# A change to a kernel

A Trainium2 kernel in raw Bass. Each change is traced through the code before it is run; then its result is given, and at the end why.

## The inputs

The reference program's inputs, by name, type and shape:

~~~text
x: float32 [2, 512, 512]
ctx_2048: float32 [2, 1024, 512]
mask_BxS2_bk0: bool [2, 1024]
mask_BxS2_ff1: float32 [2, 1024]
L0_attn_Wq: float32 [512, 512]
L0_attn_Wk: float32 [512, 512]
L0_attn_Wv: float32 [512, 512]
L0_attn_Wo: float32 [512, 512]
L0_ffn_gate_weight: float32 [16, 512]
L0_ffn_e_score_correction_bias: float32 [16]
L0_ffn_gate_proj: float32 [16, 352, 512]
L0_ffn_up_proj: float32 [16, 352, 512]
L0_ffn_down_proj: float32 [16, 512, 352]
L0_ffn_shared_gate_w: float32 [704, 512]
L0_ffn_shared_up_w: float32 [704, 512]
L0_ffn_shared_down_w: float32 [512, 704]
L1_attn_w_in: float32 [3072, 512]
L1_attn_w_out: float32 [512, 2048]
L1_attn_rms_w: float32 [512]
L1_xattn_Wq: float32 [512, 512]
L1_xattn_bq: float32 [512]
L1_xattn_Wk: float32 [512, 512]
L1_xattn_bk: float32 [512]
L1_xattn_Wv: float32 [512, 512]
L1_xattn_bv: float32 [512]
L1_xattn_Wqf: float32 [64, 32]
L1_xattn_Wkf: float32 [64, 32]
L1_xattn_Wo: float32 [512, 512]
L1_xattn_bo: float32 [512]
L1_ffn_w_shared1: float32 [512, 352]
L1_ffn_w_shared2: float32 [352, 512]
L1_ffn_w1: float32 [8, 512, 352]
L1_ffn_w2: float32 [8, 352, 512]
L1_ffn_w_router: float32 [512, 8]
~~~

## The kernel

This version passes the check below. Parts that the changes do not touch are left out, as marked.

~~~python
from contextlib import ExitStack
import concourse.bass as bass
from concourse import mybir
F32 = mybir.dt.float32
F32R = mybir.dt.float32r
BF16 = mybir.dt.bfloat16
I32 = mybir.dt.int32
U8 = mybir.dt.uint8
ALU = mybir.AluOpType
ACT = mybir.ActivationFunctionType
AX = mybir.AxisListType
P = 128
B, T, D = 2, 512, 512
NTOK = B * T
NT = NTOK // P
# ... lines 16 to 25 left out
class Signal:
    def __init__(self, sem):
        self.sem, self.value, self.by, self.planned, self.raised = sem, {}, {}, 0, {}
    def plan(self, key, by=1):
        assert key not in self.value, key
        self.planned += by
        self.value[key], self.by[key] = self.planned, by
    def after(self, *key):
        return self.sem, self.value[key]
    def up(self, *key):
        step = 16 if self.by[key] >= 16 else 1
        self.raised[key] = self.raised.get(key, 0) + step
        assert self.raised[key] <= self.by[key], key
        return self.sem, step
class Chain:
    def __init__(self, sem):
        self.sem, self.n = sem, 0
    def up(self):
        self.n += 1
        return self.sem, 1
    def now(self):
        return self.sem, self.n
# ... lines 48 to 285 left out
class Attention:
# ... lines 287 to 293 left out
    def __init__(self, k, name, w_qkv, w_out, heads, qtiles, hd, rotary=None, rms=None):
# ... lines 295 to 312 left out
        self.top, self.total, self.inv = (sb(x, [self.SLOTS, 4]) for x in ("top", "total", "inv"))
# ... lines 314 to 370 left out
    def plan(self):
        k, N = self.k, self.name
        sig = lambda x: k.event(x, "a")
        self.s_w = [sig("w0"), sig("w1")]
        self.s_cs = sig("cs")
        self.s_turn = [sig("turn0"), sig("turn1")]
        self.s_stack = [[sig(f"stack{s}{part}") for part in range(2)] for s in range(2)]
        self.s_proj, self.s_vt, self.s_s, self.s_tp, self.s_av, self.s_out = map(sig, (
            "proj", "vt", "s", "tp", "av", "out"))
        self.s_whi, self.s_hi, self.s_vev, self.s_vhi, self.s_ex, self.s_phi, self.s_ohi, self.s_rhi = map(
            sig, ("whi", "hi", "vev", "vhi", "ex", "phi", "ohi", "rhi"))
        self.s_lo, self.s_vlo, self.s_mx, self.s_inv, self.s_plo, self.s_x, self.s_olo, self.s_p1, self.s_p3 = map(
            sig, ("lo", "vlo", "mx", "inv", "plo", "x", "olo", "p1", "p3"))
        self.s_zero, self.s_wlo, self.s_p2, self.s_nrm = map(sig, ("zero", "wlo", "p2", "nrm"))
# ... lines 385 to 402 left out
        for m in self.loops:
# ... lines 404 to 406 left out
            for x in self.fill(m):
# ... lines 408 to 435 left out
                elif x[0] == "T":
# ... lines 437 to 462 left out
        up, dn = slice(0, hd), slice(hd, P)
# ... lines 464 to 470 left out
    def sp(self, entry):
        e, N = self.k.sp, self.name
# ... lines 473 to 482 left out
        for m in self.loops:
# ... lines 484 to 493 left out
            elif 2 <= m < 2 + len(self.k.clearings):
# ... lines 495 to 501 left out
        for to, of in self.moves(*x)[half]:
# ... lines 503 to 518 left out
        e, N = self.k.pool, self.name
# ... lines 520 to 557 left out
        e, N = self.k.pool, self.name
# ... lines 559 to 561 left out
    def act(self, entry):
        e, N = self.k.act, self.name
# ... lines 564 to 566 left out
        for m in self.loops:
# ... lines 568 to 575 left out
            if 0 <= m < self.M:
                sl = m % self.SLOTS
                for ci, chunk in enumerate(self.CHUNKS):
                    e.wait_ge(*self.s_mx.after(N, m, chunk[-1][0]))
                    for i, off in chunk:
                        E = self.E[sl][:, self.E_AT[i]:self.E_AT[i] + P * (i + 1)]
                        x = e.activation(E, E, ACT.Exp, scale=-1.0, bias=self.top[:, sl, i:i + 1],
# ... lines 583 to 603 left out
        e, N = self.k.act, self.name
# ... lines 605 to 613 left out
        e, N = self.k.act, self.name
# ... lines 615 to 620 left out
        e, N = self.k.act, self.name
# ... lines 622 to 648 left out
    def dve(self, entry, loaded=None):
        e, N, X = self.k.dve, self.name, self.k.X
# ... lines 651 to 660 left out
        for m in self.loops:
            if m == self.M and self.rotary is None:
                e.wait_ge(*self.k.s_cleared.after())
            if 0 <= m < self.M:
                sl = m % self.SLOTS
                for ci, chunk in enumerate(self.CHUNKS):
                    bank = self.k.bank[self.score_bank[m, ci]]
                    e.wait_ge(*self.s_s.after(N, m, ci))
                    for i, off in chunk:
                        w = P * (i + 1)
                        e.tensor_tensor_reduce(self.E[sl][:, self.E_AT[i]:self.E_AT[i] + w], self.causal[:, T - w:T],
                                               bank[:, off:off + w], -1.0, HUGE, ALU.add, ALU.min,
                                               self.top[:, sl, i:i + 1]).then_inc(*self.s_mx.up(N, m, i))
# ... lines 674 to 701 left out
        e, N, s = self.k.dve, self.name, self.slot[x]
# ... lines 703 to 708 left out
    def _dve_fill(self, m):
        e, N, X = self.k.dve, self.name, self.k.X
        for x in self.fill(m):
# ... lines 712 to 720 left out
            elif x[0] == "T":
# ... lines 722 to 727 left out
            else:
# ... lines 729 to 732 left out
                elif g == 0 and self.norm.rms is not None:
# ... lines 734 to 739 left out
        e, N = self.k.pe, self.name
# ... lines 741 to 758 left out
    def _pe_fill(self, m, emptied):
        e, N, Q = self.k.pe, self.name, self.qtiles
        y = lambda kk, a: (self.k.YH[:, kk, a], self.k.YL[:, kk, a])
        for x in self.fill(m):
# ... lines 763 to 775 left out
            elif x[0] == "T":
# ... lines 777 to 799 left out
        e, N = self.k.pe, self.name
# ... lines 801 to 823 left out
        e, N, sl = self.k.pe, self.name, m % self.SLOTS
# ... lines 825 to 839 left out
        e, N = self.k.pe, self.name
# ... lines 841 to 861 left out
class Memory:
    HALF = CT // 2
    def __init__(self, k, ctxT, ctx_rows, mask):
        self.k, self.ctxT, self.rows, self.mask = k, ctxT, ctx_rows, mask
# ... lines 866 to 875 left out
        self.top, self.total = sb("top", [NT, 2]), sb("total", [NT, 2])
        self.nb, self.inv = sb("nb", [NT]), sb("inv", [NT])
        self.norm = Norm(k, "m", lambda nm, shape: sb(f"n_{nm}", shape), banks=list(range(NT)))
        sig = lambda x: k.event(x, "m")
        self.s_mask, self.s_c0, self.s_c1, self.s_r = map(sig, ("mask", "c0", "c1", "r"))
        self.s_ones, self.s_mf, self.s_mb, self.s_clo_pool, self.s_rlo_pool = map(
            sig, ("ones", "mf", "mb", "clo_pool", "rlo_pool"))
        self.s_valid, self.s_clo_dve, self.s_rlo_dve = map(sig, ("valid", "clo_dve", "rlo"))
        self.s_chi, self.s_rhi, self.s_phi, self.s_ex = map(sig, ("chi", "rhi", "phi", "ex"))
        self.s_s, self.s_tp, self.s_out = map(sig, ("s", "tp", "out"))
        self.s_nb, self.s_plo, self.s_x = map(sig, ("nb", "plo", "x"))
# ... lines 887 to 910 left out
    def sp(self, entry):
# ... lines 912 to 916 left out
        for b in range(B):
# ... lines 918 to 924 left out
            e.dma_start(self.rraw[:, :, :], self.rows[b]).then_inc(*self.s_r.up(b))
# ... lines 926 to 1002 left out
    def dve(self, entry):
# ... lines 1004 to 1014 left out
        for n in range(NT + 2):
# ... lines 1016 to 1019 left out
            elif n < NT:
# ... lines 1021 to 1033 left out
    def _dve_top(self, n):
        e, d, nb = self.k.dve, self.k.d, self.nb[:, n:n + 1]
        for h in range(2):
            e.wait_ge(*self.s_s.after(n, h))
            e.tensor_reduce(self.top[:, n, h:h + 1], self.k.bank[(2 * n + h) % 4][:, :], AX.X, ALU.max).then_inc(*d.up())
        e.wait_ge(*d.now())
        e.tensor_reduce(nb, self.top[:, n, :], AX.X, ALU.max, negate=True).then_inc(*d.up())
# ... lines 1041 to 1119 left out
            if bk in emptied:
                e.wait_ge(*emptied[bk])
            product(e, self.k.bank[bk][:, :], [(self.k.YH[:, kk, ts], self.k.YL[:, kk, ts]) for kk in range(KD)],
                    [(self.CH[:, kk, a], self.CL[:, kk, a]) for kk in range(KD)], last=False)
            if i % TT == 0 and h == 0:
                e.wait_ge(*self.s_mb.after(b))
            e.matmul(self.k.bank[bk][:, :], self.ones[:, :], self.mb[:, b, a], start=False, stop=True).then_inc(
                *self.s_s.up(i, h))
            emptied[bk] = self.s_ex.after(i, h)
    def end(self):
        self.scope.close()
        return self.s_x.after(NT - 1)
class Mixture:
    XB, OB, UB, DB = 3, 2, 3, 3
    def __init__(self, k, name, w_up, w_down, routed, shared, gated, router, bias, top):
        self.k, self.name, self.w_up, self.w_down = k, name, w_up, w_down
        self.R, self.shared, self.gated, self.router, self.bias, self.top = routed, shared, gated, router, bias, top
        self.NR = (top * NTOK + routed * (P - 1)) // P
        self.scope = s = ExitStack()
        sb = lambda nm, shape, dt=F32: k.sb(f"{name}_{nm}", shape, dt, s)
        self.sb = sb
        R, cols = routed, INNER * (2 if gated else 1)
        self.cols = cols
        self.uraw, self.draw = sb("uraw", [KD, cols]), sb("draw", [3, D])
        self.UH, self.UL = sb("UH", [self.UB, KD, cols], F32R), sb("UL", [self.UB, KD, cols], F32R)
        self.DH, self.DL = sb("DH", [self.DB, 3, D], F32R), sb("DL", [self.DB, 3, D], F32R)
        self.rows = [sb(f"row{i}", [D])[:, :] for i in range(NT)]
        raw = self.uraw[:, :, :].rearrange("p k n -> p (k n)")
        spare = [raw[:, a:a + D] for a in range(0, KD * cols - D + 1, D)] + [self.draw[:, c, :] for c in range(3)]
        self.back = [self.rows, spare + [sb(f"back{i}", [D])[:, :] for i in range(len(spare), NT)]]
        xb, ob = sb("xb", [self.XB * D]), sb("ob", [self.OB * D])
        self.xb, self.ob = ([x[:, i * D:(i + 1) * D] for i in range(n)] for x, n in ((xb, self.XB), (ob, self.OB)))
        self.scratch, self.taken = {"early": xb, "late": ob}, {"early": 0, "late": 0}
        self.XH, self.XL = sb("XH", [KD, P], F32R), sb("XL", [KD, P], F32R)
        self.gate = sb("gate", [INNER])
        self.HH, self.HL = sb("HH", [3, P], F32R), sb("HL", [3, P], F32R)
        self.rw, self.RH, self.RL = sb("rw", [KD, R]), sb("rh", [KD, R], F32R), sb("rl", [KD, R], F32R)
        self.bs, self.sc, self.den = sb("bs", [R]), sb("sc", [NT, R]), sb("den", [NT])
        self.chosen = sb("chosen", [NT + 1, R], BF16)
        self.idx = sb("idx", [top, NT], mybir.dt.uint32)
        self.wj = sb("wj", [top, NT])
        self.owner, self.ends = sb("owner", [64], mybir.dt.int32), sb("ends", [R + 2], mybir.dt.int32)
        self.norm = Norm(k, name, lambda nm, shape: sb(f"n_{nm}", shape), self.rows)
        self.steps = [("shared", 0, i) for i in range(NT)] + [("routed", None, i) for i in range(self.NR)] + [
            ("shared", x, i) for x in range(1, shared) for i in range(NT)]
        self.first, self.last = NT, NT + self.NR - 1
        self.groups = 4 if bias is not None else 1
        self.experts = [0] + [shared + g * (R // self.groups) + x for x in range(R // self.groups)
                              for g in range(self.groups)] + list(range(1, shared))
        self.plan()
    def scratched(self, name, where, shape):
        n = 1
        for x in shape:
            n *= x
        at = self.taken[where]
        self.taken[where] += n
        assert self.taken[where] <= self.scratch[where].shape[1], name
        a = self.scratch[where][:, at:at + n]
        if len(shape) == 1:
            return a
        return a.rearrange("p (a b) -> p a b", b=shape[1])
    def banked(self, bank, at, shape):
        n = 1
        for x in shape:
            n *= x
        a = self.k.bank[bank][:, at:at + n]
        return a if len(shape) == 1 else a.rearrange("p (a b) -> p a b", b=shape[1])
    def out_bank(self, n):
        return 6 if n < self.first else 6 + n % 2
    def in_turn(self, a):
        return a.rearrange("p t (g s) -> p t s g", g=self.groups)
    def turns(self, a):
        return a.rearrange("p t (s g) -> p t s g", g=self.groups)
    def plan(self):
        k, N = self.k, self.name
        sig = lambda x: k.event(x, "f")
        self.s_router, self.s_bias = sig("router"), sig("bias")
        self.s_up, self.s_down = sig("up"), sig("down")
        self.s_xin = [sig(f"x_in{i}") for i in range(self.XB)]
        self.s_kept = [sig(f"kept{i}") for i in range(self.OB)]
# ... lines 1200 to 1206 stand in the diff
            sig, ("rlo", "shifted", "chosen", "place", "idx", "owner", "ends"))
        self.s_xlo, self.s_hid, self.s_htlo, self.s_ev, self.s_x = map(sig, ("xlo", "hid", "htlo", "ev", "x"))
        self.s_across, self.s_turned = sig("across"), sig("turned")
        self.s_logits, self.s_pos, self.s_xt, self.s_g, self.s_u, self.s_ht, self.s_out = map(
            sig, ("logits", "pos", "xt", "g", "u", "ht", "out"))
        self.s_router.plan((N,), 16)
        if self.bias is not None:
            self.s_bias.plan((N,), 16)
        else:
            self.s_shifted.plan((N,))
        for s_ in (self.s_rhi, self.s_rlo, self.s_logits, self.s_prob, self.s_chosen, self.s_pos, self.s_place,
                   self.s_owner, self.s_ends):
            s_.plan((N,))
        for b in range(B):
            self.s_across.plan((N, b))
            self.s_turned.plan((N, b))
        for kk in range(KD):
            self.s_uhi_act.plan((N, kk))
        for i in range(2):
            self.s_dhi_act.plan((N, i))
        for w in range(len(self.experts)):
            self.s_up.plan((N, w), 16)
            for s_ in (self.s_ulo, self.s_dlo) + ((self.s_uhi, self.s_dhi) if w else ()):
                s_.plan((N, w))
            self.s_down.plan((N, w), 32)
        W = len(self.experts)
        for w in range(self.UB + 1, W + 1):
            self.s_passed.plan((N, w))
            if w == min(self.R - self.top + 4, W):
                self.s_passed.plan((N, "early", 0))
            if w == (W - 1 if self.shared > 1 else W):
# ... lines 1238 to 1244 stand in the diff
            if n == self.last and self.shared == 1:
                for t in range(self.OB):
                    self.s_ev.plan((N, "landed", t))
            if self.gated:
                self.s_hid.plan((N, n))
                self.s_u.plan((N, n))
            if kind == "routed":
                self.s_xin[i % self.XB].plan((N, i), 16)
                self.s_kept[i % self.OB].plan((N, i), 16)
                for s_ in (self.s_xt, self.s_xhi, self.s_xlo):
                    s_.plan((N, i))
        for j in range(self.top):
            for i in range(NT):
                self.s_got[j % 2][i].plan((N, j), 16)
        self.ahead = 2 if self.shared > 1 else 0
        first = min(2, self.top)
        self.order = [(j, i) for j in range(first) for i in range(NT)] + [
            (j, i) for b in range(B) for j in range(first, self.top) for i in range(b * TT, b * TT + TT)]
        self.adds = [x for x in self.order if x[0] >= self.ahead]
        for j, i in self.adds:
            self.s_x.plan((N, j, i))
        self.added = {}
    def buffer(self, w):
        return (self.s_ulo.value[self.name, w]) % self.UB
    def down_buffer(self, w):
        return (self.s_dlo.value[self.name, w]) % self.DB
    def sp(self, entry):
        e, N = self.k.sp, self.name
        e.wait_ge(*entry)
        e.dma_start(self.rw[:, :, :], self.router.rearrange("(k p) n -> p k n", p=P)).then_inc(*self.s_router.up(N))
        if self.bias is not None:
            e.dma_start(self.bs[:, :], self.bias.rearrange("(a n) -> a n", a=1).broadcast_to([P, self.R])).then_inc(
                *self.s_bias.up(N))
        for n in range(self.first - 2, self.last + 3):
# ... lines 1279 to 1285 stand in the diff
                    *self.s_xin[i % self.XB].up(N, i))
            i = n - 2 - self.first
            if i >= 0:
                e.wait_ge(*self.s_ev.after(N, self.first + i))
                e.dma_start(self.k.table[i * P:i * P + P, :], self.ob[i % self.OB]).then_inc(
                    *self.s_kept[i % self.OB].up(N, i))
    def sp_landed(self):
        e, N = self.k.sp, self.name
        e.wait_ge(*self.s_ev.after(N, self.last))
        for t in range(self.OB):
            i = self.NR - self.OB + t
            e.wait_ge(*self.s_kept[i % self.OB].after(N, i))
            e.sem_inc(*self.s_ev.up(N, "landed", t))
    def pool(self, entry):
        e, N, W = self.k.pool, self.name, len(self.experts)
        e.wait_ge(*entry)
        self._load_up(0)
        self._load_down(0)
        e.wait_ge(*self.norm.s_y.after(N, NT - 1))
        for kk in range(KD):
            e.wait_ge(*self.s_uhi_act.after(N, kk))
            m = low_part(e, self.UL[:, self.buffer(0), kk, :], self.uraw[:, kk, :], self.UH[:, self.buffer(0), kk, :])
        m.then_inc(*self.s_ulo.up(N, 0))
        self._load_up(1)
        for i, half in enumerate(self.halves()):
            e.wait_ge(*self.s_dhi_act.after(N, i))
            m = self._down_low(0, half)
        m.then_inc(*self.s_dlo.up(N, 0))
        self._load_down(1)
        for w in (1, 2):
            self._up(w)
            self._down(w)
        for j in range(self.top):
            e.wait_ge(*self.s_idx.after(N, j))
# ... lines 1320 to 1328 stand in the diff
        e.wait_ge(*self.s_ends.after(N))
        for w in range(4, W + 1):
            if (w - 4) % 4 == 0:
                n = min(4, W + 1 - w)
                regs = self.k.pool_registers[0:n]
                self._load_bounded(e, self.k.pool_loaded[0:n], regs, self.ends[0:1, w - 4:w - 4 + n])
            e.wait_ge(self.s_out.sem, regs[(w - 4) % 4])
            e.sem_inc(*self.s_passed.up(N, w))
            if w < W:
# ... lines 1338 to 1345 stand in the diff
        if self.shared == 1:
            self._gather_early(1)
        else:
            for j in range(self.ahead):
                for i in range(NT):
                    self._pool_add(j, i)
            for i in range(self.OB):
                e.wait_ge(*self.s_kept[i].after(N, [t for t in range(self.NR) if t % self.OB == i][-1]))
        for j, i in self.order[2 * NT:]:
            e.wait_ge(*(self.added[j - 2, i] if j - 2 < self.ahead else self.s_x.after(N, j - 2, i)))
            self._gather(j, i)
    def _gather_early(self, j):
        e, N, W = self.k.pool, self.name, len(self.experts)
        if j:
            e.wait_ge(*self.s_ulo.after(N, W - 1))
            e.wait_ge(*self.s_dlo.after(N, W - 1))
        reg = self.k.pool_registers[4]
        self._load_bounded(e, self.k.pool_loaded[0:1], [reg], self.ends[0:1, self.R + j:self.R + j + 1])
        e.wait_ge(self.s_ev.sem, reg)
        e.sem_inc(*self.s_passed.up(N, "early", j))
        for i in range(NT):
            self._gather(j, i)
    def _load_bounded(self, e, loaded, to, of):
        e.reg_load(loaded, of)
        for reg, x in zip(to, loaded):
            e.reg_alu(reg, x, 1, ALU.max)
    def _pool_add(self, j, i):
        e, X, row, g = self.k.pool, self.k.X, self.back[j % 2][i], self.k.g
        e.wait_ge(*self.s_got[j % 2][i].after(self.name, j))
        e.tensor_scalar(row, row, self.wj[:, j, i:i + 1], 0.0, ALU.mult, ALU.add).then_inc(*g.up())
        e.wait_ge(*g.now())
        if j:
            e.wait_ge(*self.added[j - 1, i])
        e.tensor_tensor(X[:, i, :], X[:, i, :], row, ALU.add).then_inc(*g.up())
        self.added[j, i] = g.now()
    def _gather(self, j, i):
        self.k.pool.indirect_dma_start(
            out=self.back[j % 2][i], out_offset=None, in_=self.k.table[0:self.NR * P, :],
            in_offset=bass.IndirectOffsetOnAxis(ap=self.idx[:, j, i:i + 1], axis=0)).then_inc(
            *self.s_got[j % 2][i].up(self.name, j))
    def halves(self):
        return (slice(0, P), slice(0, 2)), (slice(0, 96), slice(2, 3))
    def _load_up(self, w):
        e, N = self.k.pool, self.name
        if w:
            e.wait_ge(*self.s_ulo.after(N, w - 1))
        e.dma_start(self.uraw[:, :, :], self.w_up[self.experts[w]]).then_inc(*self.s_up.up(N, w))
    def _down_low(self, w, half):
        (ps, ks), b = half, self.down_buffer(w)
        return low_part(self.k.pool, self.DL[ps, b, ks, :], self.draw[ps, ks, :], self.DH[ps, b, ks, :])
    def _load_down(self, w):
        e, N, x = self.k.pool, self.name, self.experts[w]
        if w:
            e.wait_ge(*self.s_dlo.after(N, w - 1))
        e.dma_start(self.draw[:, 0:2, :], self.w_down[x, 0:256, :].rearrange("(k p) n -> p k n", p=P)).then_inc(
            *self.s_down.up(N, w))
        e.dma_start(self.draw[0:96, 2, :], self.w_down[x, 256:INNER, :]).then_inc(*self.s_down.up(N, w))
    def _up(self, w):
        e, N, b = self.k.pool, self.name, self.buffer(w)
        e.wait_ge(*self.s_up.after(N, w))
        e.tensor_copy(self.UH[:, b, :, :], self.uraw[:, :, :]).then_inc(*self.s_uhi.up(N, w))
        e.wait_ge(*self.s_uhi.after(N, w))
        low_part(e, self.UL[:, b, :, :], self.uraw[:, :, :], self.UH[:, b, :, :]).then_inc(*self.s_ulo.up(N, w))
        if w + 1 < len(self.experts):
            self._load_up(w + 1)
    def _down(self, w):
        e, N, b = self.k.pool, self.name, self.down_buffer(w)
        e.wait_ge(*self.s_down.after(N, w))
        for ps, ks in self.halves():
            m = e.tensor_copy(self.DH[ps, b, ks, :], self.draw[ps, ks, :])
        m.then_inc(*self.s_dhi.up(N, w))
        e.wait_ge(*self.s_dhi.after(N, w))
        for half in self.halves():
            m = self._down_low(w, half)
        m.then_inc(*self.s_dlo.up(N, w))
        if w + 1 < len(self.experts):
            self._load_down(w + 1)
    def act(self, entry):
        e, N, bank = self.k.act, self.name, self.k.bank
        e.wait_ge(*entry)
        e.wait_ge(*self.s_router.after(N))
        e.activation(self.RH[:, :, :], self.rw[:, :, :], ACT.Copy).then_inc(*self.s_rhi.up(N))
        self.norm.act(then=self._act_first)
        self._act_logits(1)
        if self.bias is not None:
            e.wait_ge(*self.s_logits.after(N))
            e.activation(self.sc[:, :, :], self._logits(), ACT.Sigmoid).then_inc(*self.s_prob.up(N))
        else:
            e.wait_ge(*self.s_shifted.after(N))
            e.activation(self.sc[:, :, :], self.sc[:, :, :], ACT.Exp).then_inc(*self.s_prob.up(N))
        for n in range(len(self.steps)):
            if n == self.first:
                self._act_rows(0)
            e.wait_ge(*self.s_g.after(N, n))
# ... lines 1440 to 1451 left out
        e, N = self.k.act, self.name
# ... lines 1453 to 1455 left out
        e, N = self.k.act, self.name
# ... lines 1457 to 1462 left out
        e, N, b, db = self.k.act, self.name, self.buffer(0), self.down_buffer(0)
# ... lines 1464 to 1478 left out
        e, N, X, bank = self.k.dve, self.name, self.k.X, self.k.bank
# ... lines 1480 to 1523 left out
        e, N = self.k.dve, self.name
# ... lines 1525 to 1528 left out
        e, N, X = self.k.dve, self.name, self.k.X
# ... lines 1530 to 1540 left out
    def _add(self, j, i):
        e, N, X = self.k.dve, self.name, self.k.X
# ... lines 1543 to 1547 left out
        if j == self.top - 1 and self.bias is not None:
            e.wait_ge(*self.x_last[i])
            self.k.row_stats(i)
    def _ranks(self, v, same, before, ge, top):
# ... lines 1552 to 1567 left out
        e.tensor_scalar(before, before, 0.5 - top, None, ALU.is_ge).then_inc(*d.up())
# ... lines 1569 to 1574 left out
    def _largest(self, v, above):
        e, d, R, top = self.k.dve, self.k.d, self.R, self.top
# ... lines 1577 to 1583 left out
        least = best[:, :, top - 1:top].broadcast_to([P, NT, R])
# ... lines 1585 to 1598 left out
        e.scalar_tensor_tensor(out=both, in0=nth, scalar=float(top), in1=equal, op0=ALU.is_le,
# ... lines 1600 to 1604 left out
    def _route(self):
        e, d, N, R = self.k.dve, self.k.d, self.name, self.R
# ... lines 1607 to 1688 left out
        end, before, place = late("end", [R]), early("before", [R]), late("place", [NT, R])
# ... lines 1690 to 1716 left out
        one, spot = [ones[:, 0:NT, :], ones[:, NT:, :]], late("spot", [self.top, NT])
        e.wait_ge(*self.s_place.after(N))
        for j in range(self.top):
# ... lines 1720 to 1750 left out
        for j in range(self.top):
# ... lines 1752 to 1759 left out
    def _tables(self, end, ones, count):
        e, d, N, R, NR = self.k.dve, self.k.d, self.name, self.R, self.NR
# ... lines 1762 to 1765 left out
        x = R - self.top
# ... lines 1767 to 1783 left out
    def pe(self, entry):
        e, N, bank = self.k.pe, self.name, self.k.bank
# ... lines 1786 to 1793 left out
        for n in range(len(self.steps) + 1):
# ... lines 1795 to 1805 left out
            if n < len(self.steps):
                e.wait_ge(*(self.s_hid if self.gated else self.s_gate).after(N, n))
                e.wait_ge(*emptied[1])
                for c, (r0, rows) in enumerate(ITILES):
                    m = e.transpose(bank[1][0:rows, c * P:(c + 1) * P], self.gate[:, r0:r0 + rows], self.k.ident[:, :])
# ... lines 1811 to 1813 left out
        e, N = self.k.pe, self.name
# ... lines 1815 to 1822 left out
        e, N, R = self.k.pe, self.name, self.R
# ... lines 1824 to 1832 left out
        e, N, R = self.k.pe, self.name, self.R
# ... lines 1834 to 1840 left out
        e, N, R = self.k.pe, self.name, self.R
# ... lines 1842 to 1851 left out
    def _weights_at(self, n, at):
        e, N = self.k.pe, self.name
# ... lines 1854 to 1868 left out
        e.wait_ge(self.s_ulo.sem, reg)
        at[n] = (reg, bass.ds(v % self.UB, 1), bass.ds(v % self.DB, 1))
    def _pe_up(self, n, at, emptied):
        e, N, bank = self.k.pe, self.name, self.k.bank
# ... lines 1873 to 1889 left out
    def _pe_down(self, n, at, emptied):
        e, N, bk = self.k.pe, self.name, self.out_bank(n)
# ... lines 1892 to 1896 left out
        else:
            e.wait_ge(self.s_dlo.sem, reg)
# ... lines 1899 to 1902 left out
        product(e, self.k.bank[bk][:, :], [(self.HH[0:rows, c, :], self.HL[0:rows, c, :])
                                           for c, (_, rows) in enumerate(ITILES)],
                [(flat(self.DH[0:rows, buf, c, :]), flat(self.DL[0:rows, buf, c, :]))
                 for c, (_, rows) in enumerate(ITILES)]).then_inc(*self.s_out.up(N, n))
        emptied[bk] = self.s_ev.after(N, n)
    def done(self, i):
        return self.s_x.after(self.name, self.top - 1, i)
    def end(self):
        self.scope.close()
        return self.s_x.after(self.name, self.top - 1, NT - 1)
class Linear:
# ... lines 1914 to 1916 left out
    def __init__(self, k, t, free):
# ... lines 1918 to 1950 left out
        sig = lambda x: k.event(x, "l")
        self.s_w, self.s_small, self.s_fr, self.s_ctx, self.s_am, self.s_bo = map(
            sig, ("w", "small", "fr", "ctx", "am", "bo"))
        self.s_frz, self.s_zero, self.s_flo, self.s_wlo_pool, self.s_clo_pool = map(
            sig, ("frz", "zero", "flo", "wlo", "clo_pool"))
        self.s_whi, self.s_fhi, self.s_chi, self.s_khi, self.s_vhi, self.s_kfhi = map(
            sig, ("whi", "fhi", "chi", "hi", "vhi", "kfhi"))
        self.s_kvhi, self.s_qhi, self.s_qfhi, self.s_ohi = map(sig, ("kvhi", "qhi", "qfhi", "ohi"))
        self.s_wlo_dve, self.s_clo_dve, self.s_klo, self.s_v, self.s_kf, self.s_vlo, self.s_kflo = map(
            sig, ("wlo_dve", "clo_dve", "lo", "v", "kf", "vlo", "kflo"))
        self.s_acc, self.s_kvlo, self.s_qlo, self.s_qflo, self.s_o, self.s_olo, self.s_x = map(
            sig, ("acc", "kvlo", "qlo", "qflo", "o", "olo", "x"))
        self.s_k, self.s_vp, self.s_f, self.s_c, self.s_sum = map(sig, ("proj", "vt", "av", "xt", "ht"))
        self.s_q, self.s_qf, self.s_read, self.s_ot, self.s_out = map(sig, ("g", "u", "s", "ot", "out"))
# ... lines 1965 to 2062 left out
        for event, which in ((self.s_clo_pool, self.pools(b, h)), (self.s_clo_dve, range(KD))):
# ... lines 2064 to 2101 left out
    def act(self, entry):
# ... lines 2103 to 2135 left out
        for b in range(B):
            for c in range(KD + 1):
# ... lines 2138 to 2151 left out
                elif b == 0 and c == 3:
# ... lines 2153 to 2183 left out
    def dve(self, entry):
# ... lines 2185 to 2222 left out
        for b in range(B):
            for c in range(KD + 1):
# ... lines 2225 to 2236 left out
                elif b == 0 and c == KD:
# ... lines 2238 to 2259 left out
        before = (b, i - 1) if i else (b - 1, CT - 1)
# ... lines 2261 to 2441 left out
def program(nc, t):
    with ExitStack() as ctx:
# ... lines 2444 to 2455 left out
        rows = lambda x: x.rearrange("b (t p) d -> p (b t) d", p=P)
        for i, s in enumerate(s_in):
            k.sp.dma_start(k.X[:, 2 * i:2 * i + 2, :], rows(t["x"])[:, 2 * i:2 * i + 2, :]).then_inc(*s.up())
# ... lines 2459 to 2470 left out
        stages = (
                lambda: Attention(k, "a0", t["a0_qkv"], t["a0_wo"], heads=4, qtiles=1, hd=32),
                lambda: Memory(k, t["ctxT"], t["ctx"], t["mem_mask"]),
                lambda: Mixture(k, "f0", t["f0_up"], t["f0_down"], routed=16, shared=2, gated=True,
                                router=t["f0_router"], bias=t["f0_bias"], top=6),
# ... lines 2476 to 2478 left out
                lambda: Mixture(k, "f1", t["f1_up"], t["f1_down"], routed=8, shared=1, gated=False,
                                router=t["f1_router"], bias=None, top=2))
# ... lines 2481 to 2494 left out
        for i in range(NT):
            k.sp.wait_ge(*stage.done(i))
            k.sp.dma_start(rows(t["out"])[:, i:i + 1, :], k.X[:, i:i + 1, :]).then_inc(*s_end.up())
# ... lines 2498 to 2530 left out
    up = np.stack(two(i["L0_ffn_shared_up_w"]) + list(i["L0_ffn_up_proj"]))
# ... lines 2532 to 2562 left out
~~~

## The check

Each version is built for the chip and then run in the instruction-level simulator with its race detector on. The run must end, and the outputs must be finite and agree with the reference within bounds. A version can fail by a data race, a semaphore race, a deadlock, NaN or inf, wrong values, a read of memory that it has not written, or a refusal by the build. The simulator fills memory that was never written with NaN and refuses most reads of bytes that still belong to an earlier tile.

## Change 1, to the kernel above

~~~diff
--- before.py
+++ after.py
@@ -1200,7 +1200,7 @@
         self.s_uhi_act, self.s_dhi_act, self.s_rhi, self.s_prob = map(sig, ("uhi_act", "dhi_act", "rhi", "prob"))
         self.s_xhi, self.s_gate, self.s_hthi = map(sig, ("xhi", "gate", "hthi"))
         self.s_uhi, self.s_ulo, self.s_dhi, self.s_dlo = map(sig, ("uhi", "ulo", "dhi", "dlo"))
-        self.s_sent = [sig(f"sent{j}") for j in range(6)]
+        self.s_sent = [sig(f"sent{x}") for x in range(2)]
         self.s_got = [[sig(f"got{x}_{i}") for i in range(NT)] for x in range(2)]
         self.s_passed = sig("passed")
         self.s_rlo, self.s_shifted, self.s_chosen, self.s_place, self.s_idx, self.s_owner, self.s_ends = map(
@@ -1238,7 +1238,8 @@
                 self.s_passed.plan((N, "early", 1))
         for j in range(self.top):
             self.s_idx.plan((N, j))
-            self.s_sent[j].plan((N,), 16 * NT)
+            for i in range(NT):
+                self.s_sent[i % 2].plan((N, j, i), 16)
         for n, (kind, _, i) in enumerate(self.steps):
             for s_ in (self.s_gate, self.s_hthi, self.s_htlo, self.s_ev, self.s_g, self.s_ht, self.s_out):
                 s_.plan((N, n))
@@ -1279,7 +1280,8 @@
             i = n + 2 - self.first
             if i < self.NR:
                 if i < self.top:
-                    e.wait_ge(*self.s_sent[i].after(N))
+                    for t in (NT - 2, NT - 1):
+                        e.wait_ge(*self.s_sent[t % 2].after(N, i, t))
                 if i >= self.XB:
                     e.wait_ge(*self.s_xt.after(N, i - self.XB))
                 e.dma_start(self.xb[i % self.XB], self.k.table[i * P:i * P + P, :]).then_inc(
@@ -1320,9 +1322,13 @@
             if j == 0:
                 e.wait_ge(*self.k.s_cleared.after())
             for i in range(NT):
+                if i >= 2:
+                    e.wait_ge(*self.s_sent[i % 2].after(N, j, i - 2))
+                elif j:
+                    e.wait_ge(*self.s_sent[i % 2].after(N, j - 1, NT - 2 + i))
                 e.indirect_dma_start(out=self.k.table[0:self.NR * P, :],
                                      out_offset=bass.IndirectOffsetOnAxis(ap=self.idx[:, j, i:i + 1], axis=0),
-                                     in_=self.rows[i], in_offset=None).then_inc(*self.s_sent[j].up(N))
+                                     in_=self.rows[i], in_offset=None).then_inc(*self.s_sent[i % 2].up(N, j, i))
         e.wait_ge(*self.s_out.after(N, NT - 1))
         self._up(3)
         self._down(3)
@@ -1338,8 +1344,8 @@
                 self._up(w)
                 self._down(w)
             if w == min(self.R - self.top + 4, W):
-                for j in range(self.top):
-                    e.wait_ge(*self.s_sent[j].after(N))
+                for t in (NT - 2, NT - 1):
+                    e.wait_ge(*self.s_sent[t % 2].after(N, self.top - 1, t))
                 self._gather_early(0)
             if w == W - 1 and self.shared > 1:
                 self._gather_early(1)
~~~

### Trace

1. The hunks in order.
 - Hunk 1: `self.s_sent` shrinks from six Signals, one per choice `j`, to two, `sent0` and `sent1`, picked by the parity of a token tile.
 - Hunk 2: the plan changes from one entry of `16 * NT` = 128 per `j` to one of 16 per pair `(j, i)`.
 - Hunk 3: the SP loads of `self.k.table` into `self.xb` wait for tiles 6 and 7 of choice `i` instead of `s_sent[i]`.
 - Hunk 4: the Pool scatters of `self.rows[i]` into the table get a wait before each and raise `s_sent[i % 2]`.
 - Hunk 5: before `_gather_early(0)` Pool waits for tiles 6 and 7 of the last choice instead of all `top` sums.

 No buffer, bank or shape moves.

2. Planned values. NTOK = 1024, so NT = 8. `self.s_sent[i % 2].plan((N, j, i), 16)` gives each parity four entries per `j`. For f0, if the Signal begins at 0, `(0,0)` = 16, `(0,2)` = 32, `(0,4)` = 48, `(0,6)` = 64 on sem 0, and `(0,1)` to `(0,7)` get 16 to 64 on sem 1. In general the value is 64*j + 16*(i//2 + 1). With top = 6 the last values are `(5,6)` = 384 and `(5,7)` = 384. The keys are distinct, so `assert key not in self.value` holds. f1 has its own name in the key and top = 2, adding 128 to each. If the Signal is kept across the stages the total is 512, below what `s_down` plans in f0 alone: 18 experts times 32 = 576. The size is no new extreme.

3. Raises. `up(N, j, i)` finds `by` = 16, returns step 16, and `raised` becomes 16 ≤ 16. Each pair is raised once in the double loop. The old key `(N,)` appears nowhere in the printed lines. Lines 1440 to 1905 are partly left out; they are marked as untouched, and no printed line shows DVE, ACT or PE using `s_sent`.

4. The Pool loop by hand, f0.
 - j = 0: i = 0 and i = 1 take neither branch and issue at once, on sems 0 and 1. i = 2 waits `(0,0)` = 16 on sem 0, then issues. i = 3 waits `(0,1)` = 16 on sem 1. i = 7 waits `(0,5)` = 48 on sem 1.
 - j = 3: i = 0 waits `(2, 6)` = 192 on sem 0, i = 1 waits `(2, 7)` = 192 on sem 1; i = 2 waits `(3,0)` = 208.
 - j = 5: i = 6 waits `(5,4)` = 368 and raises to 384; i = 7 does the same on sem 1.

 The parities agree each time: `NT - 2 + i` is 6 for i = 0 and 7 for i = 1.

5. Can two scatters share one semaphore in flight? The Trainium skill's DMA page warns that with two DMAs in flight on one semaphore, early engine completions of the later one fill the count of the earlier. Here each scatter on a parity is issued only after Pool has seen the full 16 of the one before it on that parity. At most one DMA per semaphore is in flight, two in all. A value of 16*k therefore means exactly the first k have landed. The partial-count danger is closed by `e.wait_ge(*self.s_sent[i % 2].after(N, j, i - 2))` and its `elif j` partner.

6. First scatter of f1. j = 0, i = 0 has no wait. Could a scatter of f0 still be in flight on sem 0? In f0 Pool reaches `w == min(16 - 6 + 4, 18)` = 14 and waits for `(5,6)` and `(5,7)`, the last on each sem. Pool comes to f1 later in its own stream, so both are drained. SP's f0 waits on `s_sent` lie at i < 6, ahead of its later f0 loads. Their data feeds the routed steps, whose `s_ev` and gathers end the stage. They have passed before f1's increments.

7. SP's loads. For i = 0 it waits `(0,6)` = 64 on sem 0 and `(0,7)` = 64 on sem 1. Sem 0 at 64 means tiles 0, 2, 4, 6 have landed; sem 1 means 1, 3, 5, 7. Together that is the old set of eight. For i = 3 the values are 256 and 256, covering choices 0 to 3. For i = 5 they are 384 and 384, the whole scatter. Loads i ≥ 6 follow these waits on SP. The old code's waits covered choices 0 to i, and the new ones cover the same. A later choice j > i is left unordered against load i under either version; the index arithmetic that separates them is in left-out lines, and the diff does not weaken that ordering.

8. Could SP's wait at 64 be met by different increments? Pool may pass its own wait at 64 and issue `(1,0)`, raising sem 0 to 65 and onward while SP has not yet looked. The increments of `(1,0)` begin only after 64 was reached by the four before it, since Pool's issue waits on that same value. SP's `wait_ge` is thus always first met by the same increment. There is no clear here, and the count only rises. No race of meaning.

9. SP's write-back `e.dma_start(self.k.table[...], self.ob[...])` for i = 0 comes at n = first + 2, after load 4 in the same trip. Before and after the diff it follows the waits for choices 0 to 4 and not choice 5. Its order against choice 5 is the same as it was, so no ordering is lost.

10. Reuse of `self.rows`. `back[0]` is `self.rows`, so gather 0 overwrites what the scatters read. All 48 scatters must be done. Hunk 5 waits `(5,6)` = 384 on sem 0 and `(5,7)` = 384 on sem 1, which covers 24 even and 24 odd scatters. In f1, top = 2, W = 9, the branch is at `w == min(10, 9)` = 9, inside `range(4, 10)`; it waits `(1,6)` and `(1,7)`, covering all 16. The same waits put every scatter into the table ahead of the gathers out of it.

11. Is there a cycle of waits? The added Pool waits depend only on scatters Pool has already issued. Each scatter needs `s_idx(j)` and, for j = 0, `s_cleared`, both waited beforehand. Experts 0 to 2 are prepared before the loop, and `s_out.after(N, NT - 1)` with `_up(3)` come after it as before. Pool reaches them later in time, but nothing a scatter needs comes from them. SP's waits at i < top need only those scatters. For top = 2, SP asks for `(0,t)` and `(1,t)`, both planned and raised.

12. Legality. The DMA raises by 16, as the skill's DMA page asks. Source, destination and offset operands are unchanged. Four fewer semaphores are requested, so no limit is approached. How `event` hands out names is left out, but both names used existed before.

13. Weighing. The riskiest new access is gather 0 writing `self.rows` and reading the table after only two waits. It is closed by the two waits of step 10, since 384 on each semaphore is the full count of its 24 scatters. The next is SP's wait against Pool's next increment, ordered by Pool's own wait on the same value. No fault was found in the printed lines; what remains is an unseen user of `s_sent` or a stricter semaphore rule. The forecast is that the version passes, with scatters less overlapped.

Verdict before the run: it passes the check (chance of passing: 90 in 100).

### Result

The version passed the check. It also gave the right result on a Trainium2 chip.

## Why change 1 passed

A near version failed with a semaphore race:

~~~text
SemaphoreRace: Pool (I-5153) waits for semaphore $189 f_sent0 >= 16, which can be met by Pool (I-5147) (incremented it to 16) and also by Pool (I-5150) (incremented it to 32): on hardware the wait may pass after either.
~~~

From that version to this one (the hunks that bear on the fault; 2 others are left out):

~~~diff
--- before.py
+++ after.py
@@ -1201,5 +1201,5 @@
         self.s_xhi, self.s_gate, self.s_hthi = map(sig, ("xhi", "gate", "hthi"))
         self.s_uhi, self.s_ulo, self.s_dhi, self.s_dlo = map(sig, ("uhi", "ulo", "dhi", "dlo"))
-        self.s_sent = [sig(f"sent{j}") for j in range(6)]
+        self.s_sent = [sig(f"sent{x}") for x in range(2)]
         self.s_got = [[sig(f"got{x}_{i}") for i in range(NT)] for x in range(2)]
         self.s_passed = sig("passed")
@@ -1239,5 +1239,6 @@
         for j in range(self.top):
             self.s_idx.plan((N, j))
-            self.s_sent[j].plan((N,), 16 * NT)
+            for i in range(NT):
+                self.s_sent[i % 2].plan((N, j, i), 16)
         for n, (kind, _, i) in enumerate(self.steps):
             for s_ in (self.s_gate, self.s_hthi, self.s_htlo, self.s_ev, self.s_g, self.s_ht, self.s_out):
@@ -1322,10 +1324,10 @@
             for i in range(NT):
                 if i >= 2:
-                    e.wait_ge(*self._sent_so_far(j, i - 1))
+                    e.wait_ge(*self.s_sent[i % 2].after(N, j, i - 2))
                 elif j:
-                    e.wait_ge(*self._sent_so_far(j - 1, NT - 1 + i))
+                    e.wait_ge(*self.s_sent[i % 2].after(N, j - 1, NT - 2 + i))
                 e.indirect_dma_start(out=self.k.table[0:self.NR * P, :],
                                      out_offset=bass.IndirectOffsetOnAxis(ap=self.idx[:, j, i:i + 1], axis=0),
-                                     in_=self.rows[i], in_offset=None).then_inc(*self.s_sent[j].up(N))
+                                     in_=self.rows[i], in_offset=None).then_inc(*self.s_sent[i % 2].up(N, j, i))
         e.wait_ge(*self.s_out.after(N, NT - 1))
         self._up(3)
@@ -1359,7 +1361,4 @@
             e.wait_ge(*(self.added[j - 2, i] if j - 2 < self.ahead else self.s_x.after(N, j - 2, i)))
             self._gather(j, i)
-    def _sent_so_far(self, j, n):
-        sem, all_sent = self.s_sent[j].after(self.name)
-        return sem, all_sent - 16 * (NT - n)
     def _gather_early(self, j):
         e, N, W = self.k.pool, self.name, len(self.experts)
~~~

The easiest place to break is the throttle in the Pool scatter loop, where two scatters are in flight. `self.s_sent[i % 2].up(N, j, i)` puts them on different semaphores. `e.wait_ge(*self.s_sent[i % 2].after(N, j, i - 2))`, or its `elif j` partner, lets each parity's next scatter issue only after the last one's full 16. So one scatter at most is in flight per semaphore, and each planned value has a single meaning. The last values, 384 on both in f0, stand for all 48 scatters before `_gather_early(0)` overwrites `self.rows`.

The near version kept one semaphore per choice. Scatters i = 0 and 1 of j = 0 both raised `f_sent0` with no wait between them. Before i = 2, `_sent_so_far(0, 1)` gave 128 - 16 * 7 = 16. The message says that this wait can be met by I-5147 or I-5150, likely those two scatters.

The message states the rule. The Trainium skill's DMA page supports it: two DMAs in flight on one semaphore can fill each other's count, so when completions are waited for one by one instead of as a full total, each in-flight slot needs its own. The kernel before the change also shared a semaphore per choice, but waited only for its full 16 * NT = 128, which needs all eight scatters.

The trace in hindsight. The forecast was right. Step 5 decided it: one DMA in flight per semaphore, closed by the wait on i - 2. Step 8 added that the next increment cannot begin before the waited value is reached.
Step 1 is false where Pool scatters "get a wait before each": i = 0 and 1 of j = 0 get none, so f0 has 46 added waits for 48 scatters. Step 4 has this right.
The recounted values 64, 192, 208, 256, 368 and 384, the 576 of `s_down`, and the branch at w = 14 and w = 9 hold.
Steps 2, 6 and 12 leaned on the left-out `event`; step 7 left the order against later choices to unseen index code. The pass settles these for the check, and the chip run gave the right result.

To carry over. When DMA completions are waited for one by one instead of as a full total, check that each semaphore has at most one DMA in flight: here the next on it is issued only after a wait for the previous one's full count.
